# A change to a kernel

A Trainium2 kernel in raw Bass. Each change is traced through the code before it is run; then its result is given, and at the end why.

## The inputs

From the reference program:

~~~python
kernel_name = 'mk_conv_seq_d2_conv_nchw512_8b27bb'
~~~

The reference program's inputs, by name, type and shape:

~~~text
x: float32 [1, 512, 64, 64]
L0_conv_gn_w: float32 [512]
L0_conv_gn_b: float32 [512]
L0_conv_wq: float32 [512, 512]
L0_conv_bq: float32 [512]
L0_conv_wk: float32 [512, 512]
L0_conv_bk: float32 [512]
L0_conv_wv: float32 [512, 512]
L0_conv_bv: float32 [512]
L0_conv_wo: float32 [512, 512]
L0_conv_bo: float32 [512]
L1_conv_w_qkv: float32 [1536, 512]
L1_conv_w_dw: float32 [1536, 1, 5, 5]
L1_conv_w_pw: float32 [192, 8, 8]
L1_conv_w_proj: float32 [512, 1024]
L1_conv_bn_gamma: float32 [512]
L1_conv_bn_beta: float32 [512]
~~~

## The kernel

This version passes the check below. Parts that the changes do not touch are left out, as marked.

~~~python
from contextlib import ExitStack
import concourse.bass as bass
from concourse import mybir
F32 = mybir.dt.float32
F32R = mybir.dt.float32r
ALU = mybir.AluOpType
ACT = mybir.ActivationFunctionType
AX = mybir.AxisListType
P = 128
C = 512
IMG = 64
N = IMG * IMG
KC = C // P
BANK = 512
CHUNKS = N // BANK
# ... lines 16 to 18 left out
HD = C // HEADS
# ... lines 20 to 23 left out
class Scratch:
    def __init__(self, nc):
        self.qh = nc.dram_tensor("scratch_qh", (C, N), F32, kind="Internal").ap()
        self.ql = nc.dram_tensor("scratch_ql", (C, N), F32, kind="Internal").ap()
# ... lines 28 to 34 stand in the diff
def stage_qkv(nc, x, chan, wqT, wkT, wvT, bv, group_mean, scr, v_tok):
    with ExitStack() as ctx:
        def sb(name, shape, dt=F32):
            return ctx.enter_context(nc.sbuf_tensor(name, shape, dt))
        def sem(name):
            return ctx.enter_context(nc.semaphore(name))
        xs = sb("a_x", [P, KC, N])
# ... lines 42 to 58 left out
        ps = [ctx.enter_context(nc.psum_tensor(f"a_ps{i}", [P, BANK], F32)) for i in range(8)]
# ... lines 60 to 75 left out
        stored = [sem(f"a_stored_{r}") for r in "qk"]
        TILES = 12
        block = ctx.enter_context(nc.Block())
        @block.sync
        def _(sp):
# ... lines 81 to 87 left out
            with sp.Fori(0, CHUNKS // 2) as i:
                for b in range(2):
                    n = i * 2 + b
                    for r, (hi_d, lo_d) in enumerate(((scr.qh, scr.ql), (scr.kh, scr.kl))):
                        sp.wait_ge(low_done, done(n * 8 + 4 * r + 4))
                        for dst, src in ((hi_d, high), (lo_d, low)):
                            sp.dma_start(
                                dst.rearrange("(k p) n -> p k n", p=P)[:, :, bass.ds(n * BANK, BANK)],
                                src[:, r, :, :].bitcast(F32)).then_inc(stored[r], 16)
# ... lines 97 to 99 left out
        def _(dve):
# ... lines 101 to 142 left out
            for at in (slice(0, BANK), slice(BANK, N)):
                for k in range(KC):
                    dve.tensor_scalar(xs[:, k, at], xs[:, k, at], aff[:, 0, 0, k:k + 1],
                                      aff[:, 0, 1, k:k + 1], ALU.mult, ALU.add).then_inc(qn_ready, 1)
            with dve.Fori(0, CHUNKS // 2) as i:
                for b in range(2):
                    n = i * 2 + b
                    for m in range(8):
# ... lines 151 to 153 left out
                        if t == 0:
                            dve.wait_ge(stored[r], done(n * 32))
                        bias = par[:, t, 2 + r:3 + r]
# ... lines 157 to 159 left out
                    for t in range(4):
                        g = b * TILES + 8 + t
                        dve.wait_ge(mm_done, done(n * TILES + 8 + t + 1))
# ... lines 163 to 165 left out
        def _(act):
# ... lines 167 to 173 left out
            def normalise(n, b):
                for k in range(KC):
                    last = act.activation(vn[:, b, k, :], xs[:, k, bass.ds(n * BANK, BANK)], ACT.Identity,
                                          bias=aff[:, 1, 1, k:k + 1], scale=aff[:, 1, 0, k:k + 1])
                last.then_inc(vn_ready, 1)
            def pair(i, final):
                for b in range(2):
                    n = i * 2 + b
                    if not (final and b == 1):
                        act.wait_ge(qn_ready, 2 * KC)
                        act.wait_ge(mm_done, done(n * TILES))
                        normalise(n + 1, 1 - b)
                    for m in range(8):
                        r, t = m // 4, m % 4
                        g = b * TILES + m
                        act.wait_ge(mm_done, done(n * TILES + m + 1))
                        if t == 0:
                            act.wait_ge(stored[r], done(n * 32))
                            act.wait_ge(low_done, done(n * 8))
                        act.activation(high[:, r, t, :], ps[g % 8][:], ACT.Identity,
                                       bias=par[:, t, 2 + r:3 + r]).then_inc(high_done, 1)
# ... lines 195 to 235 left out
def stage_attention(nc, x, scr, v_tok, x1, x_in, ident_d):
# ... lines 237 to 259 left out
    with ExitStack() as ctx:
        def sb(name, shape, dt=F32):
            return ctx.enter_context(nc.sbuf_tensor(name, shape, dt))
        def pb(name, shape):
            return ctx.enter_context(nc.psum_tensor(name, shape, F32))
        def sem(name):
            return ctx.enter_context(nc.semaphore(name))
# ... lines 267 to 303 left out
        den_stored = sem("b_den_stored")
# ... lines 305 to 340 left out
        def _(sp):
# ... lines 342 to 344 left out
            def load_k(head, par):
                for row, name in ((0, "kh"), (HD, "kl"), (2 * HD, "kh")):
                    sp.dma_start(kst[row:row + HD, par, :].bitcast(F32), heads[name][head]).then_inc(k_in[par], 16)
# ... lines 348 to 351 left out
            def load_shift(u, b):
                sp.wait_ge(shift_low, done(u + 1))
                for half, row in ((0, mhigh), (1, mlow)):
                    sp.dma_start(qst[SUMS + half:SUMS + half + 1, b, :].bitcast(F32).rearrange(
                        "o (t j) -> o t j", j=P),
                        row[:].bitcast(F32)).then_inc(shift_in, 16)
# ... lines 358 to 378 left out
            def turn(i, first, final):
                for u, head, par, c in units(i):
                    place = par * UNITS + c
                    if not (first and place == 0):
                        store(u - 1, head if c else head - 1, (c - 1) % UNITS)
                    sp.wait_ge(scored, done(u * HS))
                    if not (final and place + 3 >= TURN):
                        load_q(i * HEADS_PER_TURN + (place + 3) // UNITS, (place + 3) % UNITS, (place + 3) % QBUF)
                    if c == 0 and not (first and par == 0) and not (final and par == 1):
                        load_k(head + 1, 1 - par)
                    if final and 2 <= place < 6:
                        load_x(place - 2)
                    if not (final and place == TURN - 1):
                        load_shift(u + 1, (place + 1) % QBUF)
# ... lines 393 to 420 left out
        def _(pe):
# ... lines 422 to 438 left out
            def times_v(u, head, par, c, pair):
# ... lines 440 to 444 left out
                for half in range(2):
                    for odd in range(2):
                        kt = 2 * pair + odd
                        row = (half * 2 + odd) * HD
                        mm = pe.matmul(pout[row:row + HD, :], vst[:, par, kt, :],
# ... lines 450 to 452 left out
            def denominators(u, o):
# ... lines 454 to 456 left out
                for half in range(2):
                    for s in range(2):
                        row = (half * 2 + s) * HD
                        mm = pe.matmul(pden[row:row + 1, :], ones[:],
# ... lines 461 to 472 left out
            def turn(i, first, final):
                for u, head, par, c in units(i):
                    place = par * UNITS + c
                    behind = not (first and place == 0)
                    pe.wait_ge(shift_in, done((u + 1) * 32))
                    for pair in range(PAIRS):
                        ahead, products = max_part(pair)
                        target = place + ahead
                        if final and target >= TURN:
                            products = ()
                        t_par, t_buf = target // UNITS % 2, target % QBUF
                        if pair == PAIRS - EARLY and products:
                            pe.wait_ge(q_in[t_buf], done((i * (TURN // QBUF) + target // QBUF + 1) * 48))
                            if target % UNITS == 0:
                                pe.wait_ge(k_in[t_par], done((i + target // TURN + 1) * 48))
                        for part in range(4):
                            scores(u, 4 * pair + part, par, place % QBUF)
                            for m in products[part:part + 1] if part < 3 else ():
                                max_product(u + ahead, m, t_par, t_buf)
                        if pair % 2:
                            for old in (pair - 3, pair - 2):
                                if old >= 0:
                                    times_v(u, head, par, c, old)
                                elif behind:
                                    times_v(u - 1, head, par if c else 1 - par, (c - 1) % UNITS, PAIRS + old)
                        if pair % (OCT // 2) == OCT // 2 - 1:
                            o = pair // (OCT // 2)
                            if o:
                                denominators(u, o - 1)
                            elif behind:
                                denominators(u - 1, OCTS - 1)
                        for m in products[3:]:
                            max_product(u + ahead, m, t_par, t_buf)
                        if pair == PAIRS - EARLY and not (final and place == TURN - 1):
                            transpose_shift(u + 1)
# ... lines 508 to 515 left out
        def _(act):
            def read_out(u):
                act.wait_ge(times_v_done, done((u + 1) * PAIRS))
                act.wait_ge(out_stored, done(u * 32))
                act.activation(outn[:], pout[:], ACT.Copy).then_inc(out_read, 1)
            def read_den(u):
                act.wait_ge(den_done, done((u + 1) * OCTS))
                act.wait_ge(den_stored, done(u * 32))
                act.activation(outd[:], pden[:], ACT.Copy).then_inc(den_read, 1)
# ... lines 525 to 529 left out
            def copy_v(head, par):
                act.activation(vst[:, par, :, :], v_tok[:, :, bass.ds(head * HD, HD)],
                               ACT.Copy).then_inc(v_in, 1)
# ... lines 533 to 553 left out
            def turn(i, first, final):
                for u, head, par, c in units(i):
                    place = par * UNITS + c
                    unit(u, head, par, c, not (first and place == 0),
                         c == 1 and not (final and par == HEADS_PER_TURN - 1), not (final and place == TURN - 1))
# ... lines 559 to 567 left out
        def _(dve):
# ... lines 569 to 576 left out
            def low_shift(u):
                dve.wait_ge(shift_high, done(u + 1))
                dve.wait_ge(shift_in, done(u * 32))
                dve.scalar_tensor_tensor(mlow[:], pmax[max_bank(T_AT)][0:QT, 0:P], -1.0, mhigh[:].bitcast(F32),
                                         ALU.mult, ALU.subtract).then_inc(shift_low, 1)
# ... lines 582 to 597 left out
            def turn(i, final):
                for u, head, par, c in units(i):
                    place = par * UNITS + c
                    for pair in range(PAIRS):
                        ahead, products = max_part(pair)
                        if final and place + ahead >= TURN:
                            products = ()
                        shift = not (final and place == TURN - 1)
                        if pair == PAIRS - EARLY and shift:
                            top(u + 1, (place + 1) % 2)
                        for n in range(PER_PAIR):
                            if n == PER_PAIR - 1 and pair % (OCT // 2) == OCT // 2 - 1:
                                o = pair // (OCT // 2)
                                add(u * OCTS + o, o % 2)
                            if products:
                                read_max(u + ahead, products[n], (place + ahead) % 2)
                            if n == 0 and pair == PAIRS - EARLY + 1 and shift:
                                low_shift(u + 1)
# ... lines 616 to 618 left out
def stage_output(nc, x1, x_in, chan_o, woT, ident_d, scr):
    R2 = 0.5 ** 0.5
    RING = 3
    WIDE = N // 2
    with ExitStack() as ctx:
        def sb(name, shape, dt=F32):
            return ctx.enter_context(nc.sbuf_tensor(name, shape, dt))
        def pb(name):
            return ctx.enter_context(nc.psum_tensor(name, [P, BANK], F32))
        def sem(name):
            return ctx.enter_context(nc.semaphore(name))
# ... lines 630 to 639 left out
        dens = sb("c_dens", [P, 2, BANK])
# ... lines 641 to 646 left out
        den_in = sem("c_den_in")
        ident_in = sem("c_ident_in")
        w_in = sem("c_w_in")
        att_in = [sem(f"c_att_in{r}") for r in range(RING)]
# ... lines 651 to 666 left out
        def _(sp):
            for s in range(2):
                sp.dma_start(dens[:, s, :], scr.att_den[:, s, :].rearrange("h (a n) -> h a n", n=BANK)).then_inc(den_in, 16)
            sp.dma_start(ident[:], ident_d).then_inc(ident_in, 16)
            for n in range(CHUNKS):
                r, at = n % RING, slice(n * BANK, (n + 1) * BANK)
                if n >= RING:
                    sp.wait_ge(att_low, n - RING + 1)
# ... lines 675 to 681 left out
        def _(pe):
# ... lines 683 to 693 left out
            for n in range(CHUNKS):
                if n + 1 < CHUNKS:
                    lay_out(n + 1)
                for t in range(KC):
# ... lines 698 to 707 left out
                    for k in range(KC):
                        mm = pe.matmul(pout[t][:], w_hi[:, k, t * P:(t + 1) * P], att_lo[:, n % 2, k, :],
                                       start=False, stop=(k == KC - 1))
                    mm.then_inc(mm_done, 1)
        @block.scalar
        def _(act):
            act.wait_ge(ident_in, 16)
            rows = ident[:].rearrange("p (h n) -> p n h", n=CHUNKS)
            for n in range(CHUNKS):
                act.activation(sel[:, n, :, :], rows[:, n, :].unsqueeze(2).to_broadcast([P, HEADS, HD]),
                               ACT.Copy).then_inc(selected, 1)
            act.wait_ge(w_in, 32)
            act.activation(w_hi[:], w[:], ACT.Copy).then_inc(w_high, 1)
# ... lines 721 to 723 left out
            def scale(half):
                for k in range(KC):
                    at = x1[:, k, half * WIDE:(half + 1) * WIDE]
                    act.activation(at, at, ACT.Identity, bias=bor[:, k:k + 1], scale=R2).then_inc(scaled, 1)
            scale(0)
            for n in range(CHUNKS):
# ... lines 730 to 732 left out
                act.activation(att_hi[:, n % 2, :, :], att[:, n % RING, :, :], ACT.Copy).then_inc(att_high, 1)
# ... lines 734 to 736 left out
        def _(dve):
            def quotients(n):
                r = n % RING
                dve.wait_ge(att_in[r], (n // RING + 1) * 32)
                dve.tensor_tensor(att[:, r, :, :], att[:, r, :, :], odd[:, r, :, :], ALU.add).then_inc(joined, 1)
                dve.wait_ge(joined, n + 1)
                for k in range(KC):
                    dve.wait_ge(spread, n * KC + k + 1)
                    dve.tensor_tensor(att[:, r, k, :], att[:, r, k, :], pinv[k][:], ALU.mult).then_inc(divided, 1)
# ... lines 746 to 751 left out
            dve.wait_ge(den_in, 32)
            dve.tensor_tensor(dens[:, 0, :], dens[:, 0, :], dens[:, 1, :], ALU.add).then_inc(chain, 1)
            dve.wait_ge(chain, 1)
            dve.reciprocal(inv[:], dens[:, 0, :]).then_inc(chain, 1)
# ... lines 756 to 763 left out
            for n in range(CHUNKS):
# ... lines 765 to 768 left out
                for t in range(KC):
# ... lines 770 to 773 left out
                    dve.scalar_tensor_tensor(at, pout[t][:], R2, at, ALU.mult, ALU.add).then_inc(added, 1)
GH = 8
ROLES = 3
GROUPS = C // P
# ... lines 778 to 780 left out
HPG = P // GH
EPS_ATT = 1e-15
def stage_linear(nc, w_all, dw_all, pw_all, mask_d, heads_d, ident_d, scr, x1):
    ALONE = 4
    SUPER = CHUNKS - ALONE
    TILES = GROUPS * ROLES
# ... lines 787 to 795 stand in the diff
        return i // CHUNKS % ROLES
    def chunk_of(kind, i):
        return i % CHUNKS if kind == "c" else (i + SUPER) % CHUNKS
    def main_step(kind, i):
        return i if kind == "c" else i + CHUNKS
    STEPS = LAST + CHUNKS + LAG[Q] + 2
    PIECES = [(kind, i) for i in range(LAST) for kind in "xc"]
    posts_at = {s: {kind: [i for k, i in PIECES if k == kind and main_step(k, i) + LAG[role_of(i)] == s]
                    for kind in "xc"} for s in range(STEPS)}
    times_at = {s: [(k, i) for k, i in PIECES if role_of(i) == V and main_step(k, i) + 2 == s]
                for s in range(STEPS)}
    number, before, latest = {}, {}, {}
# ... lines 808 to 824 stand in the diff
        return 0 if kind == "c" else 1
    with ExitStack() as ctx:
        def sb(name, shape, dt=F32):
            return ctx.enter_context(nc.sbuf_tensor(name, shape, dt))
        def pb(name):
            return ctx.enter_context(nc.psum_tensor(name, [P, BANK], F32))
        def sem(name):
            return ctx.enter_context(nc.semaphore(name))
# ... lines 833 to 839 stand in the diff
        dsum = sb("d_dsum", [P, 2, ALONE * BANK])
        piece = {kind: sb(f"d_piece_{kind}", [P, RING, BANK]) for kind in "cx"}
        tk = sb("d_tk", [P, 2 * CHUNKS * SUB, P])
# ... lines 843 to 851 stand in the diff
        ident = sb("d_ident", [P, P])
        pmain, pvk = pb("d_pmain"), pb("d_pvk")
        pdw = [pb(f"d_pdw{i}") for i in range(4)]
        ppost = [pb(f"d_ppost{i}") for i in range(2)]
        consts = sem("d_consts")
        zeroed = sem("d_zeroed")
# ... lines 858 to 862 left out
        burst_done = sem("d_burst_done")
        l_done = sem("d_l_done")
        x_read = sem("d_x_read")
        post_done = sem("d_post_done")
        post_read = sem("d_post_read")
        vk_done = sem("d_vk_done")
        vk_read = sem("d_vk_read")
# ... lines 870 to 875 stand in the diff
            for dst, src in ((mask, mask_d), (hmask, heads_d), (ident, ident_d)):
                sp.dma_start(dst[:], src).then_inc(consts, 16)
            for r in range(4):
                at = slice(r * BLK, (r + 1) * BLK)
                sp.dma_start(maskq[at, :], mask_d[at, at]).then_inc(consts, 16)
            def load(T):
                b = T % 2
                if T >= 2:
                    sp.wait_ge(c_done, (T - 1) * CHUNKS)
                    sp.wait_ge(dlink, (T - 1) * TAPN)
                    sp.wait_ge(built, T - 1)
                sp.dma_start(w[:, b, :, :], w_all[T].rearrange("(k p) o -> p k o", p=P)).then_inc(loaded[b], 16)
                sp.dma_start(dw[:, b, :], dw_all[T]).then_inc(loaded[b], 16)
                sp.dma_start(pw[:, b, :], pw_all[T]).then_inc(loaded[b], 16)
# ... lines 890 to 912 stand in the diff
            def build(T):
# ... lines 914 to 922 stand in the diff
                                   dw[:, b, :].unsqueeze(2).to_broadcast([P, TAPN, BLK]),
                                   ALU.mult).then_inc(built, 1)
            def blocks(g, kind):
                at = part_of(kind)
                pool.wait_ge(vk_read, g * 2 + at + 1)
                if g:
# ... lines 929 to 936 stand in the diff
                blocks(g, "c")
                build(g * ROLES + Q)
                blocks(g, "x")
                if g + 1 < GROUPS:
                    build((g + 1) * ROLES + K)
                    build((g + 1) * ROLES + V)
# ... lines 943 to 949 stand in the diff
                if n == 0:
                    pe.wait_ge(loaded[b], (T // 2 + 1) * 48)
                if i:
                    pe.wait_ge(c_read, i)
                for k in range(KC):
                    mm = pe.matmul(pmain[:], w[:, b, k, :], x1[:, k, n * BANK:(n + 1) * BANK],
                                   start=(k == 0), stop=(k == KC - 1))
                mm.then_inc(c_done, 1)
            def conv5(T):
# ... lines 959 to 961 left out
                if T:
                    pe.wait_ge(x_read, T * CHUNKS)
                for tap in range(TAPN):
                    dy, dx = tap // TAPS, tap % TAPS
                    for r in range(4):
                        rows = slice(r * BLK, (r + 1) * BLK)
                        for c in range(SUPER):
                            y = (ALONE + c) * ROWS + dy
                            mm = pe.matmul(pdw[r][c * BLK:(c + 1) * BLK, :].rearrange("p (r c) -> p r c", c=IMG),
# ... lines 971 to 983 stand in the diff
            def post(kind, i):
                pe.wait_ge(c_read if kind == "c" else x_read, i + 1)
                mine = piece[kind][:, i % RING, :]
                if role_of(i) == Q:
                    at = part_of(kind)
# ... lines 989 to 996 stand in the diff
                    for s in range(SUB):
                        tr = pe.transpose(out[:, s * P:(s + 1) * P], mine[:, s * P:(s + 1) * P], ident[:])
                    tr.then_inc(post_done, 1)
            def times_k(kind, i):
                n, at = chunk_of(kind, i), part_of(kind)
                v = v_number[kind, i]
                pe.wait_ge(post_read, number[kind, i, "tr"] + 1)
                first, end = i % CHUNKS == 0, i % CHUNKS == CHUNKS - 1
                if first and v:
                    pe.wait_ge(vk_read, group_of(i) * 2 + at)
                for s in range(SUB):
                    mm = pe.matmul(pvk[:, 0:P + 1], tk[:, (at * CHUNKS + n) * SUB + s, :], tv[kind][:, i % 2, s, :],
                                   start=(first and s == 0), stop=(end and s == SUB - 1))
                mm.then_inc(vk_done, 1)
            for s in range(STEPS):
                if s < LAST:
                    conv1(s)
                for kind, i in times_at[s]:
                    times_k(kind, i)
# ... lines 1016 to 1030 stand in the diff
                if i >= RING:
                    act.wait_ge(post_done, final[kind, i - RING] + 1)
                return piece[kind][:, i % RING, :]
            def read_conv1(i):
                T, n = i // CHUNKS, i % CHUNKS
                act.wait_ge(c_done, i + 1)
                if n == 0 and T >= 2:
                    act.wait_ge(dlink, (T - 1) * TAPN)
                    act.wait_ge(burst_done, T - 1)
                act.activation(ypad[:, T % 2, 2 + n * ROWS:2 + (n + 1) * ROWS, 2:2 + IMG],
# ... lines 1041 to 1056 stand in the diff
                if role == Q:
# ... lines 1058 to 1067 stand in the diff
                if role == K:
                    if i % CHUNKS == 0 and group:
                        end = ((group - 1) * ROLES + V) * CHUNKS + CHUNKS - 1
                        act.wait_ge(vk_done, v_number[kind, end] + 1)
                    first = (at * CHUNKS + n) * SUB
                    act.activation(tk[:, first:first + SUB, :], src, ACT.Copy).then_inc(post_read, 1)
                else:
                    if (kind, i - 2) in v_number:
                        act.wait_ge(vk_done, v_number[kind, i - 2] + 1)
                    elif group:
                        end = ((group - 1) * ROLES + V) * CHUNKS + CHUNKS - 2 + i % 2
                        act.wait_ge(vk_done, v_number[kind, end] + 1)
                    act.activation(tv[kind][:, i % 2, :, 0:P], src, ACT.Copy).then_inc(post_read, 1)
            def read_vk(kind, i):
                count = group_of(i) * 2 + part_of(kind)
# ... lines 1083 to 1085 left out
                act.activation(vks[:], pvk[:, 0:P + 1], ACT.Copy).then_inc(vk_read, 1)
            for s in range(STEPS):
                x = s - CHUNKS
                if 0 <= x < LAST and x % CHUNKS < SUPER:
                    read_conv5(x)
                if s < LAST:
                    read_conv1(s)
                for kind, i in times_at[s]:
                    if i % CHUNKS == CHUNKS - 1:
                        read_vk(kind, i)
# ... lines 1096 to 1116 stand in the diff
                    src = ypad[:, b, dy:dy + ALONE * ROWS, dx:dx + IMG]
                    if tap == 0:
                        add = dve.tensor_scalar(acc, src, dw[:, b, tap:tap + 1], None, ALU.mult)
                    else:
# ... lines 1121 to 1126 stand in the diff
    HALF = N // 2
    with ExitStack() as ctx:
        def sb(name, shape, dt=F32):
            return ctx.enter_context(nc.sbuf_tensor(name, shape, dt))
        def sem(name):
            return ctx.enter_context(nc.semaphore(name))
        w = sb("f_w", [P, MS, C])
        par = sb("f_par", [P, KC, 2])
# ... lines 1135 to 1141 stand in the diff
        var = sb("f_var", [P, KC])
        sd = sb("f_sd", [P, KC])
# ... lines 1144 to 1152 stand in the diff
        divided = sem("f_divided")
        mm_done = sem("f_mm_done")
        copied = sem("f_copied")
# ... lines 1156 to 1162 left out
        stored = sem("f_stored")
        block = ctx.enter_context(nc.Block())
        @block.sync
# ... lines 1166 to 1200 stand in the diff
                    sp.dma_start(out[t * P:(t + 1) * P, h * HALF:(h + 1) * HALF],
                                 proj[:, t, h * HALF:(h + 1) * HALF]).then_inc(stored, 16)
            sp.wait_ge(stored, KC * 2 * 16)
        @block.tensor
        def _(pe):
            pe.wait_ge(w_in, 32)
            with pe.Fori(0, CHUNKS // 2) as i:
                for b in range(2):
                    n = i * 2 + b
                    for t in range(KC):
# ... lines 1211 to 1213 left out
                        for m in range(MS):
                            mm = pe.matmul(ps[b * KC + t][:], w[:, m, t * P:(t + 1) * P], num[:, b, m, :],
                                           start=(m == 0), stop=(m == MS - 1))
                        mm.then_inc(mm_done, 1)
        @block.scalar
        def _(act):
            with act.Fori(0, CHUNKS // 2) as i:
                for b in range(2):
                    n = i * 2 + b
                    for t in range(KC):
                        act.wait_ge(mm_done, done(n * KC + t + 1))
                        act.activation(proj[:, t, bass.ds(n * BANK, BANK)], ps[b * KC + t][:],
                                       ACT.Copy).then_inc(copied, 1)
# ... lines 1227 to 1229 left out
            for t in range(KC):
                for h in range(2):
                    at = proj[:, t, h * HALF:(h + 1) * HALF]
                    act.activation(at, at, ACT.Identity, bias=coef[:, 1, t:t + 1],
                                   scale=coef[:, 0, t:t + 1]).then_inc(scaled, 1)
        @block.vector
        def _(dve):
            links = 0
            def link(ins):
                nonlocal links
# ... lines 1240 to 1250 stand in the diff
                        dve.wait_ge(num_in[b], done(16 * (n // 2 + 1)))
                    dve.wait_ge(rden_in[part], done(64 * (n + 1)))
                    at = num[:, b, part * GROUPS:(part + 1) * GROUPS, :]
                    dve.tensor_tensor(at, at, rden[:, part, :, :], ALU.mult).then_inc(divided, 1)
            def measure(n):
# ... lines 1256 to 1267 stand in the diff
            dve.wait_ge(w_in, 32)
            dve.wait_ge(measured, done(KC * CHUNKS))
            for t in range(KC):
# ... lines 1271 to 1274 left out
            link(dve.reciprocal(rstd[:], sd[:]))
            link(dve.tensor_tensor(tmp[:], rstd[:], rstd[:], ALU.mult))
            link(dve.tensor_tensor(tmp[:], tmp[:], var[:], ALU.mult))
            link(dve.tensor_scalar(tmp[:], tmp[:], -0.5, 1.5, ALU.mult, ALU.add))
            link(dve.tensor_tensor(rstd[:], rstd[:], tmp[:], ALU.mult))
            link(dve.tensor_tensor(coef[:, 0, :], rstd[:], par[:, :, 0], ALU.mult))
            link(dve.tensor_tensor(tmp[:], mv[:, :, 0], coef[:, 0, :], ALU.mult))
            dve.tensor_tensor(coef[:, 1, :], par[:, :, 1], tmp[:], ALU.subtract).then_inc(coef_ready, 1)
            for t in range(KC):
                for h in range(2):
                    dve.wait_ge(scaled, t * 2 + h + 1)
                    at = slice(h * HALF, (h + 1) * HALF)
                    dve.tensor_tensor(proj[:, t, at], proj[:, t, at], x1[:, t, at], ALU.add).then_inc(summed, 1)
def conv_seq(nc, x, chan, wqT, wkT, wvT, bv, bo, woT, w_all, dw_all, pw_all, wprojT, chan_bn,
             group_mean, mask, hmask, ident, out):
    scr = Scratch(nc)
    with nc.sbuf_tensor("v_tok", [P, N // P, C], F32) as v_tok, nc.semaphore("x_in") as x_in:
# ... lines 1292 to 1297 left out
def kernel(**inputs):
# ... lines 1299 to 1309 left out
    pw = l1["w_pw"].reshape(GROUPS, HPG, ROLES, GH, GH)[:, :, roles].transpose(0, 2, 1, 4, 3)
# ... lines 1311 to 1338 left out
~~~

## The check

Each version is built for the chip and then run in the instruction-level simulator with its race detector on. The run must end, and the outputs must be finite and agree with the reference within bounds. A version can fail by a data race, a semaphore race, a deadlock, NaN or inf, wrong values, a read of memory that it has not written, or a refusal by the build. The simulator fills memory that was never written with NaN and refuses most reads of bytes that still belong to an earlier tile.

## Change 1, to the kernel above

~~~diff
--- before.py
+++ after.py
@@ -28,7 +28,6 @@
         self.kh = nc.dram_tensor("scratch_kh", (C, N), F32, kind="Internal").ap()
         self.kl = nc.dram_tensor("scratch_kl", (C, N), F32, kind="Internal").ap()
         self.num = nc.dram_tensor("scratch_num", (2, GROUPS, P, N), F32, kind="Internal").ap()
-        self.den = nc.dram_tensor("scratch_den", (2, GROUPS, HPG, N), F32, kind="Internal").ap()
         self.rden = nc.dram_tensor("scratch_rden", (2 * GROUPS * HPG, N), F32, kind="Internal").ap()
         self.att = nc.dram_tensor("scratch_att", (2, HEADS, HD, N), F32, kind="Internal").ap()
         self.att_den = nc.dram_tensor("scratch_att_den", (HEADS, 2, N), F32, kind="Internal").ap()
@@ -787,9 +786,10 @@
     TAPN = TAPS * TAPS
     SUB = BANK // P
     K, V, Q = range(ROLES)
-    LAG = {K: 1, V: 1, Q: 3}
-    RING = 4
+    LAG = {K: 1, V: 1, Q: 2}
+    RING = 6
     OUT_RING = 4
+    QUAD = 4
     BLK = P // 4
     LAST = TILES * CHUNKS
     def role_of(i):
@@ -808,17 +808,31 @@
     for s in range(STEPS):
         for kind in "xc":
             for i in posts_at[s][kind]:
-                parts = (("num", 0), ("den", 1)) if role_of(i) == Q else (("tr", 1 if kind == "x" else 0),)
+                if role_of(i) != Q:
+                    parts = (("tr", 1 if kind == "x" else 0),)
+                elif i % QUAD == QUAD - 1:
+                    parts = (("num", 0), ("den", 1))
+                else:
+                    parts = (("num", 0),)
                 for what, bank in parts:
                     n = len(number)
                     number[kind, i, what] = n
                     before[n] = latest.get(bank)
                     latest[bank] = n
-    final = {(kind, i): number[kind, i, "den" if role_of(i) == Q else "tr"] for kind, i in PIECES}
+    final = {(kind, i): number[kind, i // QUAD * QUAD + QUAD - 1, "den"] if role_of(i) == Q
+             else number[kind, i, "tr"] for kind, i in PIECES}
     v_order = [p for s in range(STEPS) for p in times_at[s]]
     v_number = {p: n for n, p in enumerate(v_order)}
-    q_order = sorted((p for p in PIECES if role_of(p[1]) == Q), key=lambda p: number[(*p, "den")])
+    q_order = sorted((p for p in PIECES if role_of(p[1]) == Q), key=lambda p: number[(*p, "num")])
     q_number = {p: n for n, p in enumerate(q_order)}
+    quads = [p for p in q_order if p[1] % QUAD == QUAD - 1]
+    quad_number = {p: n for n, p in enumerate(quads)}
+    def inverted_before(kind, i):
+        return min(main_step(kind, i) // CHUNKS + 1, TILES)
+    quads_before = {T: [p for p in quads if inverted_before(*p) == T] for T in range(TILES + 1)}
+    quads_after = {T * CHUNKS + ALONE: quads_before[T] for T in range(TILES)}
+    quads_after[TILES * CHUNKS + ALONE] = [p for p in quads_before[TILES] if p[0] == "c"]
+    quads_after[STEPS] = [p for p in quads_before[TILES] if p[0] == "x"]
     def group_of(i):
         return i // CHUNKS // ROLES
     def part_of(kind):
@@ -833,7 +847,6 @@
         w = sb("d_w", [P, 2, KC, P])
         dw = sb("d_dw", [P, 2, TAPN])
         pw = sb("d_pw", [P, 2, P])
-        bd = sb("d_bd", [P, 2, P])
         bdq = sb("d_bdq", [P, 2, BLK])
         wtap = sb("d_wtap", [P, 2, TAPN, BLK])
         ypad = sb("d_ypad", [P, 2, PAD, PAD])
@@ -843,9 +856,9 @@
         tv = {kind: sb(f"d_tv_{kind}", [P, 2, SUB, P + 1]) for kind in "cx"}
         vks = sb("d_vks", [P, P + 1])
         num_w = sb("d_num_w", [P, 2, P])
-        den_w = sb("d_den_w", [P, 2, HPG])
+        den_w = sb("d_den_w", [P, 2, BLK])
         num = sb("d_num", [P, OUT_RING, BANK])
-        den = sb("d_den", [HPG, OUT_RING, BANK])
+        den = sb("d_den", [P, 2, BANK])
         mask = sb("d_mask", [P, P])
         maskq = sb("d_maskq", [P, BLK])
         hmask = sb("d_hmask", [P, HPG])
@@ -870,6 +883,8 @@
         vk_used = sem("d_vk_used")
         dlink = sem("d_dlink")
         stored = [sem(f"d_stored{i}") for i in range(OUT_RING)]
+        den_stored = [sem(f"d_den_stored{i}") for i in range(2)]
+        inverted = sem("d_inverted")
         block = ctx.enter_context(nc.Block())
         @block.sync
         def _(sp):
@@ -890,23 +905,35 @@
             def store(kind, i):
                 q, n, at = q_number[kind, i], chunk_of(kind, i), part_of(kind)
                 r = q % OUT_RING
-                sp.wait_ge(post_read, number[kind, i, "den"] + 1)
+                sp.wait_ge(post_read, number[kind, i, "num"] + 1)
                 sp.dma_start(scr.num[at, group_of(i), :, n * BANK:(n + 1) * BANK],
                              num[:, r, :]).then_inc(stored[r], 16)
-                sp.dma_start(scr.den[at, group_of(i), :, n * BANK:(n + 1) * BANK],
-                             den[:, r, :]).then_inc(stored[r], 16)
+            def store_quad(kind, i):
+                q, at = quad_number[kind, i], part_of(kind)
+                row = (at * GROUPS + group_of(i)) * HPG
+                sp.wait_ge(inverted, q + 1)
+                for c in range(QUAD):
+                    n = chunk_of(kind, i - QUAD + 1 + c)
+                    sp.dma_start(scr.rden[row:row + HPG, n * BANK:(n + 1) * BANK],
+                                 den[c * BLK:c * BLK + HPG, q % 2, :]).then_inc(den_stored[q % 2], 16)
             load(0)
             load(1)
             for s in range(STEPS):
                 T, k = s // CHUNKS, s % CHUNKS
                 if k == 5 and 2 <= T + 1 < TILES:
                     load(T + 1)
+                for p in quads_after.get(s, ()):
+                    store_quad(*p)
                 for kind in "xc":
                     for i in posts_at[s][kind]:
                         if role_of(i) == Q:
                             store(kind, i)
+            for p in quads_after[STEPS]:
+                store_quad(*p)
             for r in range(OUT_RING):
-                sp.wait_ge(stored[r], len(range(r, len(q_order), OUT_RING)) * 32)
+                sp.wait_ge(stored[r], len(range(r, len(q_order), OUT_RING)) * 16)
+            for r in range(2):
+                sp.wait_ge(den_stored[r], len(range(r, len(quads), 2)) * 16 * QUAD)
         @block.gpsimd
         def _(pool):
             pool.wait_ge(consts, 16 * 7)
@@ -914,9 +941,8 @@
                 b = T % 2
                 pool.wait_ge(loaded[b], (T // 2 + 1) * 48)
                 if T >= 2:
-                    pool.wait_ge(l_done, (T - 1) * ALONE)
+                    pool.wait_ge(l_done, T - 1)
                     pool.wait_ge(burst_done, T - 1)
-                pool.tensor_tensor(bd[:, b, :], pw[:, b, :], mask[:], ALU.mult)
                 pool.tensor_tensor(bdq[:, b, :], pw[:, b, 0:BLK], maskq[:], ALU.mult).then_inc(bd_made, 1)
                 pool.wait_ge(bd_made, T + 1)
                 pool.tensor_tensor(wtap[:, b, :, :], bdq[:, b, :].unsqueeze(1).to_broadcast([P, TAPN, BLK]),
@@ -929,8 +955,9 @@
                     i = ((g - 1) * ROLES + Q) * CHUNKS + CHUNKS - 1
                     pool.wait_ge(post_done, number[kind, i, "den"] + 1)
                 pool.tensor_tensor(num_w[:, at, :], vks[:, 0:P], mask[:], ALU.mult)
-                pool.tensor_scalar(den_w[:, at, :], hmask[:], vks[:, P:P + 1], None,
+                pool.tensor_scalar(den_w[:, at, 0:HPG], hmask[:], vks[:, P:P + 1], None,
                                    ALU.mult).then_inc(vk_used, 1)
+            pool.wait_ge(zeroed, 7)
             build(0)
             build(1)
             for g in range(GROUPS):
@@ -943,7 +970,7 @@
         @block.tensor
         def _(pe):
             pe.wait_ge(consts, 16 * 7)
-            pe.wait_ge(zeroed, 6)
+            pe.wait_ge(zeroed, 7)
             def conv1(i):
                 T, n = i // CHUNKS, i % CHUNKS
                 b = T % 2
@@ -971,13 +998,16 @@
                                            wtap[rows, b, tap, :], ypad[rows, b, y:y + ROWS, dx:dx + IMG],
                                            start=(tap == 0), stop=(tap == TAPN - 1))
                 mm.then_inc(burst_done, 1)
-            def mix(i):
-                T, n = i // CHUNKS, chunk_of("x", i)
-                if n == 0:
-                    pe.wait_ge(dlink, (T + 1) * TAPN)
-                    pe.wait_ge(x_read, T * CHUNKS + SUPER)
-                pe.matmul(pdw[n][:], bd[:, T % 2, :], dsum[:, T % 2, n * BANK:(n + 1) * BANK],
-                          start=True, stop=True).then_inc(l_done, 1)
+            def mix(T):
+                b = T % 2
+                pe.wait_ge(dlink, (T + 1) * TAPN)
+                pe.wait_ge(x_read, T * CHUNKS + SUPER)
+                for r in range(4):
+                    rows = slice(r * BLK, (r + 1) * BLK)
+                    for c in range(ALONE):
+                        mm = pe.matmul(pdw[r][c * BLK:(c + 1) * BLK, :], bdq[rows, b, :],
+                                       dsum[rows, b, c * BANK:(c + 1) * BANK], start=True, stop=True)
+                mm.then_inc(l_done, 1)
             def free(n):
                 if before[n] is not None:
                     pe.wait_ge(post_read, before[n] + 1)
@@ -989,8 +1019,12 @@
                     pe.wait_ge(vk_used, group_of(i) * 2 + at + 1)
                     free(number[kind, i, "num"])
                     pe.matmul(ppost[0][:], num_w[:, at, :], mine, start=True, stop=True).then_inc(post_done, 1)
-                    free(number[kind, i, "den"])
-                    pe.matmul(ppost[1][0:HPG, :], den_w[:, at, :], mine, start=True, stop=True).then_inc(post_done, 1)
+                    if i % QUAD == QUAD - 1:
+                        free(number[kind, i, "den"])
+                        for c in range(QUAD):
+                            mm = pe.matmul(ppost[1][c * BLK:(c + 1) * BLK, :], den_w[:, at, :],
+                                           piece[kind][:, (i - QUAD + 1 + c) % RING, :], start=True, stop=True)
+                        mm.then_inc(post_done, 1)
                 else:
                     free(number[kind, i, "tr"])
                     out = ppost[1 if kind == "x" else 0]
@@ -1016,15 +1050,15 @@
                 for i in posts_at[s]["x"]:
                     post("x", i)
                 x = s - CHUNKS
-                if 0 <= x < LAST and x % CHUNKS >= SUPER:
-                    mix(x)
+                if 0 <= x < LAST and x % CHUNKS == SUPER:
+                    mix(x // CHUNKS)
                 for i in posts_at[s]["c"]:
                     post("c", i)
                 if s < LAST and s % CHUNKS == CHUNKS - 1:
                     conv5(s // CHUNKS)
         @block.scalar
         def _(act):
-            act.wait_ge(zeroed, 6)
+            act.wait_ge(zeroed, 7)
             def func(i):
                 return ACT.Copy if role_of(i) == V else ACT.Relu
             def slot(kind, i):
@@ -1041,16 +1075,15 @@
                                pmain[:].rearrange("p (r c) -> p r c", c=IMG), ACT.Copy)
                 act.activation(slot("c", i), pmain[:], func(i)).then_inc(c_read, 1)
             def read_conv5(i):
-                c = i % CHUNKS
-                act.wait_ge(burst_done, i // CHUNKS + 1)
+                c = i % SUPER
+                if i % CHUNKS < SUPER:
+                    act.wait_ge(burst_done, i // CHUNKS + 1)
+                else:
+                    act.wait_ge(l_done, i // CHUNKS + 1)
                 out = slot("x", i)
                 for r in range(4):
                     last = act.activation(out[r * BLK:(r + 1) * BLK, :], pdw[r][c * BLK:(c + 1) * BLK, :], func(i))
                 last.then_inc(x_read, 1)
-            def read_mix(i):
-                T, n = i // CHUNKS, chunk_of("x", i)
-                act.wait_ge(l_done, T * ALONE + n + 1)
-                act.activation(slot("x", i), pdw[n][:], func(i)).then_inc(x_read, 1)
             def read_post(kind, i):
                 n, at, group = chunk_of(kind, i), part_of(kind), group_of(i)
                 role = role_of(i)
@@ -1058,10 +1091,14 @@
                     r = q_number[kind, i] % OUT_RING
                     act.wait_ge(post_done, number[kind, i, "num"] + 1)
                     if q_number[kind, i] >= OUT_RING:
-                        act.wait_ge(stored[r], q_number[kind, i] // OUT_RING * 32)
+                        act.wait_ge(stored[r], q_number[kind, i] // OUT_RING * 16)
                     act.activation(num[:, r, :], ppost[0][:], ACT.Copy).then_inc(post_read, 1)
-                    act.wait_ge(post_done, number[kind, i, "den"] + 1)
-                    act.activation(den[:, r, :], ppost[1][0:HPG, :], ACT.Copy, bias=EPS_ATT).then_inc(post_read, 1)
+                    if i % QUAD == QUAD - 1:
+                        act.wait_ge(post_done, number[kind, i, "den"] + 1)
+                        d = quad_number[kind, i]
+                        if d >= 2:
+                            act.wait_ge(den_stored[d % 2], d // 2 * 16 * QUAD)
+                        act.activation(den[:, d % 2, :], ppost[1][:], ACT.Copy, bias=EPS_ATT).then_inc(post_read, 1)
                     return
                 act.wait_ge(post_done, number[kind, i, "tr"] + 1)
                 src = ppost[1 if kind == "x" else 0][:].rearrange("p (s c) -> p s c", c=P)
@@ -1096,21 +1133,28 @@
                 for i in posts_at[s]["x"]:
                     read_post("x", i)
                 if 0 <= x < LAST and x % CHUNKS >= SUPER:
-                    read_mix(x)
+                    read_conv5(x)
                 for i in posts_at[s]["c"]:
                     read_post("c", i)
         @block.vector
         def _(dve):
+            dve.memset(den_w[:], 0.0).then_inc(zeroed, 1)
             for b in range(2):
                 dve.memset(ypad[:, b, :, :], 0.0).then_inc(zeroed, 1)
                 for kind in "cx":
                     dve.memset(tv[kind][:, b, :, P:P + 1], 1.0).then_inc(zeroed, 1)
+            def invert(kind, i):
+                dve.wait_ge(post_read, number[kind, i, "den"] + 1)
+                at = den[:, quad_number[kind, i] % 2, :]
+                dve.reciprocal(at, at).then_inc(inverted, 1)
             for T in range(TILES):
                 b = T % 2
+                for p in quads_before[T]:
+                    invert(*p)
                 dve.wait_ge(loaded[b], (T // 2 + 1) * 48)
                 dve.wait_ge(c_read, T * CHUNKS + ALONE + 1)
                 if T >= 2:
-                    dve.wait_ge(l_done, (T - 1) * ALONE)
+                    dve.wait_ge(l_done, T - 1)
                 acc = dsum[:, b, :].rearrange("p (r c) -> p r c", c=IMG)
                 for tap in range(TAPN):
                     dy, dx = tap // TAPS, tap % TAPS
@@ -1121,6 +1165,8 @@
                         dve.wait_ge(dlink, T * TAPN + tap)
                         add = dve.scalar_tensor_tensor(acc, src, dw[:, b, tap:tap + 1], acc, ALU.mult, ALU.add)
                     add.then_inc(dlink, 1)
+            for p in quads_before[TILES]:
+                invert(*p)
 def stage_project(nc, wprojT, chan_bn, scr, x1, out):
     BN_EPS = 1e-5
     MS = 2 * GROUPS
@@ -1135,7 +1181,6 @@
         num = sb("f_num", [P, 2, MS, BANK])
         rden = sb("f_rden", [P, 2, GROUPS, BANK])
         proj = sb("f_proj", [P, KC, N])
-        dens = proj[:, 0:2, :]
         stats = sb("f_stats", [P, KC, CHUNKS, 6])
         mv = sb("f_mv", [P, KC, 2])
         coef = sb("f_coef", [P, 2, KC])
@@ -1144,9 +1189,6 @@
         rstd = sb("f_rstd", [P, KC])
         tmp = sb("f_tmp", [P, KC])
         ps = [ctx.enter_context(nc.psum_tensor(f"f_ps{i}", [P, BANK], F32)) for i in range(8)]
-        den_in = [sem(f"f_den_in{i}") for i in range(2)]
-        inverted = sem("f_inverted")
-        inv_out = [sem(f"f_inv_out{i}") for i in range(2)]
         w_in = sem("f_w_in")
         num_in = [sem(f"f_num_in{i}") for i in range(2)]
         rden_in = [sem(f"f_rden_in{i}") for i in range(2)]
@@ -1166,35 +1208,23 @@
         def _(sp):
             for s in (*num_in, *rden_in, divided, mm_done, copied, measured):
                 sp.sem_inc(s, CREDIT)
-            def store_inverse(n, b):
-                at = bass.ds(n * BANK, BANK)
-                sp.wait_ge(inverted, n + 1)
-                sp.dma_start(scr.rden[:, at], dens[:, 1, at]).then_inc(inv_out[b], 16)
-            for s, at in zip(den_in, (slice(0, BANK), slice(BANK, N))):
-                sp.dma_start(dens[:, 0, at], scr.den.rearrange("a g h n -> (a g h) n")[:, at]).then_inc(s, 16)
             sp.dma_start(w[:], wprojT.rearrange("(m p) o -> p m o", p=P)).then_inc(w_in, 16)
             sp.dma_start(par[:], chan_bn).then_inc(w_in, 16)
-            def turn(i, final):
+            def turn(i):
                 for b in range(2):
                     n = i * 2 + b
                     at = bass.ds(n * BANK, BANK)
                     sp.wait_ge(mm_done, done(n * KC - KC))
                     sp.dma_start(num[:, b, :, :], scr.num.rearrange("a g p n -> p (a g) n")[
                         :, :, at]).then_inc(num_in[b], 16)
-                    sp.wait_ge(inv_out[b], 16 * (i + 1))
                     for part in range(2):
                         sp.wait_ge(divided, done(n * 2 + part - 1))
                         for g in range(GROUPS):
                             row = (part * GROUPS + g) * HPG
                             sp.dma_start(rden[:, part, g, :], scr.rden[row:row + HPG, at].unsqueeze(1)
                                          .to_broadcast([HPG, GH, BANK])).then_inc(rden_in[part], 16)
-                    if not final:
-                        store_inverse(n + 2, b)
-            store_inverse(0, 0)
-            store_inverse(1, 1)
-            with sp.Fori(0, CHUNKS // 2 - 1) as i:
-                turn(i, False)
-            turn(CHUNKS // 2 - 1, True)
+            with sp.Fori(0, CHUNKS // 2) as i:
+                turn(i)
             for t in range(KC):
                 for h in range(2):
                     sp.wait_ge(summed, t * 2 + h + 1)
@@ -1240,11 +1270,6 @@
                 links += 1
                 ins.then_inc(link_s, 1)
                 dve.wait_ge(link_s, links)
-            def invert(n):
-                at = slice(n * BANK, (n + 1) * BANK)
-                if n < 2:
-                    dve.wait_ge(den_in[n], 16)
-                dve.reciprocal(dens[:, 1, at], dens[:, 0, at]).then_inc(inverted, 1)
             def divide(n, b):
                 for part in range(2):
                     if part == 0:
@@ -1256,12 +1281,8 @@
                 for t in range(KC):
                     dve.wait_ge(copied, done(n * KC + t + 1))
                     dve.bn_stats(stats[:, t, n, :], proj[:, t, n * BANK:(n + 1) * BANK]).then_inc(measured, 1)
-            invert(0)
-            invert(1)
             divide(0, 0)
             for n in range(CHUNKS):
-                if n + 2 < CHUNKS:
-                    invert(n + 2)
                 if n + 1 < CHUNKS:
                     divide(n + 1, (n + 1) % 2)
                 measure(n)
~~~

### Trace

1. Hunks in order.
 - `Scratch` drops `den`.
 - `LAG[Q]` goes 3→2, `RING` 4→6, and `QUAD = 4` is new.
 - The numbering gives "den" only to `i % 4 == 3`. New tables are `quads`, `quad_number`, `quads_before` and `quads_after`.
 - `bd` goes; `den_w` is `[P,2,32]`; `den` is `[P,2,512]`; semaphores `den_stored` and `inverted` are added.
 - SP: `store` writes num only, and `store_quad` writes `scr.rden`.
 - Pool: `l_done` counts tiles, `den_w` is written in columns 0:HPG, and it waits `zeroed` 7.
 - PE: `mix(T)` makes 16 small matmuls, and `post` forms den per quad.
 - ACT: `read_conv5` reads all x pieces, and den is read per quad.
 - DVE: a `den_w` memset and `invert`.
 - Project stage: inversion, `dens` and three semaphore names go, and the SP loop becomes one `Fori`.

2. Numbering. GROUPS = 4, TILES = 12, LAST = 96, STEPS = 96+8+2+2 = 108. Q tiles are 2, 5, 8 and 11, giving 64 Q pieces and 16 quads. Per step PE posts x before c, num before den, as `number` does. At the Q-to-K boundary, step 25, c holds i=23 (lag 2) and i=24 (lag 1). `PIECES` lists 23 first, and PE and ACT walk the same list. The single `post_done` and `post_read` counters therefore match `number`.

3. Piece slots. Does the den matmul read a slot that ACT has refilled? Take the c quad i=16..19: den is posted at step 21 and reads slots 4, 5, 0, 1. Slot 4 is next filled by i=22 at step 22, and `slot` waits `final[kind, i - RING] + 1`, the den of i=19. For x the same happens at steps 29 and 30. The post precedes the refill by a step on PE, so the wait is both sufficient and reachable. `pe.wait_ge(c_read..., i + 1)` for the last piece covers the earlier three.

4. Den PSUM. `ppost[1][c * BLK:(c + 1) * BLK, :]` with K=128 and M=32 puts four column tiles in one bank. The Trainium skill (PSUM) allows different column tiles in one bank and makes `first_mm` clear only written quadrants. All 128 partitions are written, so ACT's read of `ppost[1][:]` is defined. `free(den)` follows bank 1's last use, x transposes included. The increment sits on the last matmul, and the skill says matmuls complete in program order.

5. `den_w` columns 16..31: who writes them? DVE's memset, then `zeroed`: 1 + 2·(1+2) = 7. Pool waits 7 before any `blocks`, and PE waits 7. Those rows become 0 + 1e-15, with finite reciprocal 1e15, and are not stored.

6. Mix. Was `bd` equal to `bdq` per block? `conv5` already uses `bdq` through `wtap` for output block r, so the same 32×32 block applies. Row tile r goes to bank `pdw[r]` and chunk c to partitions 32c, so different row tiles never share a bank. It overwrites conv5 results only after `x_read, T * CHUNKS + SUPER`. ACT's `c = i % SUPER` gives x index 4..7 → c 0..3, matching chunks 0..3. `conv5(T+1)` waits `x_read` (T+1)·8, after those reads. `bdq` reuse in `build(T)` and `dsum` reuse in DVE wait `l_done, T - 1`, which is mix(T-2), the same slot. Visibility of `bdq` at PE: the lines at the head of `conv5` that wait for `built` are left out; the printed `built` increment follows `bd_made`, and `conv5(T)` reads `wtap` before `mix(T)`.

7. `den` ring. Quad d writes slot d%2. ACT waits `den_stored[d % 2], d // 2 * 16 * QUAD`: for d=2, 64, exactly d=0's four DMAs; for d=15, 448, the seven odd predecessors. All same-slot increments issued before then are in the count, so partial completions of two quads cannot fill it. DVE inverts after `post_read` of the den, and SP stores after `inverted, q + 1`. `quads_before` order is c tile 2 at T=3, x tile 2 at T=4, and so on, which agrees with `quad_number`. Final waits: 8·64 per slot, and 16·16 per `stored`. These also close.

8. Deadlock question: SP blocks at step 28 on `inverted` 2. DVE reaches T=3 after tile-2 taps, which need `c_read` 21. Den posts at steps 21 and 25 need stores only from SP steps below 28. ACT's x quad at step 29 needs d=0 stored, which SP issues at step 28. A middle trip: c quads of tile 5 post at 45 and 49, while d=2, 3 stored at step 36. Last: tile 11's c quads post at 93 and 97, and SP stores them at step 100 (`quads_after[100]`). x quads post at 101 and 105, wait for those, are inverted in DVE's tail and stored after the loop. `load(4)` at step 29 follows the block at 28 but is needed by DVE only for T=4. No cycle.

9. Lag 2 against Pool: c Q's first post is step 18 and needs `vk_used` from V's end, read at step 17. For x it is steps 26 and 25. Pool's builds before those need `l_done` 1 (mix(0), step 12) at most for build(2). Later groups shift by 24 steps, for instance build(4) needs mix(2) at step 28 and blocks(1,c) is due at 42. `blocks` waits for den of i ending in 7, which exists since 7 % 4 = 3. Reachable.

10. Space, in bytes: w 4096, dw 200, pw 1024, bdq 256, wtap 6400, ypad 36992 (PAD 68), dsum 16384, piece 24576, tk 32768, tv 8256, vks 516, num_w 1024, den_w 256, num 8192, den 4096, masks 704, ident 512. The sum is 146252; with x1 at 65536 it is 211788. The skill's SBUF page leaves about 208 KiB = 212992. That leaves about 1,200 bytes, close but inside; whether anything else is live (lines left out) is not printed, and PAD's definition is left out. The change itself adds about 3.1 KiB.

11. Project stage. `scr.rden` rows `(at * GROUPS + g) * HPG` match the reader's `(part * GROUPS + g) * HPG`, and chunks go by `chunk_of`. The linear SP waits for all rden DMAs before its block ends. The removed waits guarded only the removed inversion. `num` and `rden` slot reuse keeps `mm_done` and `divided`. The four-trip `Fori` covers n = 0..7. `proj` no longer aliases `dens`, and ACT writes it before any read.

12. Weighing: no fault is met. The riskiest access is the den matmul's read of three older piece slots, closed by `final` pointing at the quad's den with RING 6. The residual doubt is the 1.2 KiB SBUF margin. The forecast is a pass.

Verdict before the run: it passes the check (chance of passing: 86 in 100).

### Result

The version passed the check. It also gave the right result on a Trainium2 chip.

## Why change 1 passed

A near version deadlocked:

~~~text
DeadlockException: Deadlock detected!
simulate(): machine quiescent with 12 timeline(s) still parked — deadlock:
  Core 0: SP waits for ACT, ACT waits for SP.
  The program has branches, so an instruction said to be still to come may never run.
  Core 0: SP is stuck at I-22960 (DMACopy, kernel.py:909): d_post_read (Sem179) is 50 and must be >= 53. ACT I-30637 (Activation, kernel.py:1101) would add 1, but ACT is stuck at it; 157 more instructions would add to it.
[cut]
~~~

From that version to this one:

~~~diff
--- before.py
+++ after.py
@@ -831,5 +831,5 @@
         return min(main_step(kind, i) // CHUNKS + 1, TILES)
     quads_before = {T: [p for p in quads if inverted_before(*p) == T] for T in range(TILES + 1)}
-    quads_after = {T * CHUNKS + ALONE + 3: quads_before[T] for T in range(TILES)}
+    quads_after = {T * CHUNKS + ALONE: quads_before[T] for T in range(TILES)}
     quads_after[TILES * CHUNKS + ALONE] = [p for p in quads_before[TILES] if p[0] == "c"]
     quads_after[STEPS] = [p for p in quads_before[TILES] if p[0] == "x"]
~~~

The tightest place is the two-slot `den` ring against SP's program order. On x piece 19 (step 29) ACT writes quad d=2 into slot 0, after `act.wait_ge(den_stored[d % 2], d // 2 * 16 * QUAD)`, a wait for 64. Those increments are the four DMAs of d=0, which SP issues in `store_quad`. `quads_after = {T * CHUNKS + ALONE: ...}` places d=0 and d=1 at step 28, ahead of step 29. DVE inverts both at the head of T=3, `store_quad` waits for that on `inverted`, and DVE needs no later SP instruction for it.

In the near version the key was 3·8+4+3 = 31. The count of posts fits its message exactly: 50 posts (numbers 0 to 49) precede the den of x 19, so that den is number 50; the c transpose of i=28 is 51 and the num of x 20 is 52. SP at step 30 therefore waits in `store` for `d_post_read` 53 while the count stands at 50. The semaphore that ACT waits on is cut from the message, but the message stops ACT at line 1101, which by the hunk header is the activation that writes `den`, and says that ACT waits for SP; of the waits printed for that read, only `den_stored` is raised by SP's DMAs. The store that would free ACT lies one step further on in SP's queue.

The rule comes from the code, and the message confirms the cycle: each engine takes its waits in program order, so a slot's release must be issued before any SP wait that depends on the slot's next writer.

The trace in hindsight. The forecast was right. Step 8 decided it: "ACT's x quad at step 29 needs d=0 stored, which SP issues at step 28", and the near version's deadlock shows that this order carries the case. Not one step is false. The step, semaphore and byte counts were recomputed: 146252 + 65536 = 211788, and a net growth of 3200 bytes. Step 10 rested on the left-out definition of PAD and on what else is live; the accepted build settles that the space suffices. Step 6 rested on the left-out head of `conv5` for the visibility of `bdq`; the passing run reports no race there.

To carry over. When a change batches stores into a small ring and schedules them by step on an in-order queue, compare the step at which each slot's store is issued with the step at which the slot is next written. Every wait on the storing queue before that store must be satisfiable without that next write.
